# A change to a kernel

A Trainium2 kernel in raw Bass. Each change is traced through the code before it is run; then its result is given, and at the end why.

## The inputs

From the reference program:

~~~python
kernel_name = 'mk_adaln_ffn_d2_seqx_r4_0c89f5'
~~~

The reference program's inputs, by name, type and shape:

~~~text
x: float32 [4, 512, 512]
fside_BxSxS_0: float32 [4, 512, 512]
cond_512: float32 [4, 128]
L0_cond_w: float32 [512]
L0_cond_u: float32 [512]
L0_ffn_gate_w: float32 [8, 512]
L0_ffn_router_bias: float32 [8]
L0_ffn_W1: float32 [8, 512, 352]
L0_ffn_W3: float32 [8, 512, 352]
L0_ffn_W2: float32 [8, 352, 512]
L0_ffn_sw1: float32 [704, 512]
L0_ffn_sw3: float32 [704, 512]
L0_ffn_sw2: float32 [512, 704]
L1_cond_w: float32 [512]
L1_cond_u: float32 [512]
L1_ffn_gate_w: float32 [14, 512]
L1_ffn_cls_w: float32 [14, 512]
L1_ffn_extra_scale: float32 [14]
L1_ffn_extra_bias: float32 [14]
L1_ffn_wg: float32 [14, 352, 512]
L1_ffn_wu: float32 [14, 352, 512]
L1_ffn_wd: float32 [14, 512, 352]
L1_ffn_sg: float32 [704, 512]
L1_ffn_su: float32 [704, 512]
L1_ffn_sd: float32 [512, 704]
~~~

## The kernel

This version passes the check below. Parts that the changes do not touch are left out, as marked.

~~~python
from contextlib import ExitStack
import numpy as np
import concourse.bass as bass
from concourse import mybir
P = 128
B, T, D = 4, 512, 512
N = B * T
NT = N // P
C = D // P
F = 352
FC = -(-F // P)
EXPERTS = (8, 14)
K = 2
SLOTS = tuple(N * K // P + e for e in EXPERTS)
UP = C * 2 * F
WC = UP + FC * D
PIECES = ((0, UP // 2), (UP // 2, UP), (UP, WC))
NP, UPP = len(PIECES), 2
UP_PIECES, DOWN_PIECES = range(UPP), range(UPP, NP)
EM, SM = max(EXPERTS), max(SLOTS)
LAYERS = len(EXPERTS)
NW = LAYERS * B * C
AHEAD_X = 4
E30 = float(np.float32(np.exp(np.float32(30.0))))
def build(nc, x, kt, cond, wdec, ub, gates, bias, scale1, wts, out):
    f32, i32, f32r = mybir.dt.float32, mybir.dt.int32, mybir.dt.float32r
    ALU, ACT, AX = mybir.AluOpType, mybir.ActivationFunctionType, mybir.AxisListType
    ds = bass.ds
    ctx = ExitStack()
    with ctx:
        def sb(name, shape, dt=f32):
            return ctx.enter_context(nc.sbuf_tensor(name, shape, dt))
        def ps(name):
            return ctx.enter_context(nc.psum_tensor(name, [P, 512], f32))
        def sem(name):
            return ctx.enter_context(nc.semaphore(name))
        base_d = nc.dram_tensor("base_d", [N + P, D], f32, kind="Internal").ap()
        x1_d = nc.dram_tensor("x1_d", [N + P, D], f32, kind="Internal").ap()
        acc_d = (x1_d, out)
        xacc = sb("xacc", [P, NT, D])
        ratio = sb("ratio", [P, B, C, T])
        raw = sb("raw", [P, WC])
# ... lines 43 to 45 left out
        before = sb("before", [P, P])
# ... lines 47 to 65 left out
        wl = sb("wl", [P, LAYERS, C])
        ul = sb("ul", [P, NW])
        dec = sb("dec", [P, LAYERS, B, C])
        osc = sb("osc", [P, LAYERS, B, C])
        tf = sb("tf", [P, B])
        dfac, sfac = sb("dfac", [P, B]), sb("sfac", [P, B])
        gw = [sb("gw0", [P, C, EXPERTS[0]]), sb("gw1", [P, C, 2 * EXPERTS[1]])]
        biasb = [sb(f"biasb{l}", [P, EXPERTS[l]]) for l in range(LAYERS)]
        scaleb = sb("scaleb", [P, EXPERTS[1]])
        iota_e = sb("iota_e", [P, EM])
        rows_j = sb("rows_j", [P, NT])
# ... lines 77 to 94 left out
        def in_slot(l):
            n = SLOTS[l]
            return flat_ratio[:, K * NT * P:K * NT * (P + 2 * n)].rearrange("p (k a s) -> p k a s", k=K * NT, a=2)
        slot_w = sb("slot_w", [P, SM])
        slot_f = sb("slot_f", [P, 2, SM])
        slot_i = sb("slot_i", [P, SM], i32)
        CHANGED, ORD, UPCODE, DOWNCODE, OTHER, BUF = range(6)
# ... lines 102 to 107 left out
        XT, GT, Y, LG = ps("XT"), ps("GT"), ps("Y"), ps("LG")
# ... lines 109 to 141 left out
        wkv = sem("wkv")
# ... lines 143 to 147 left out
        U = [0, 2 * NT + SLOTS[0]]
        X = [0, 2 * NT + SLOTS[0]]
        V = [0, NT + SLOTS[0]]
        W = [0, 3 * NP]
        def static_buffer(m):
            return WC if m // NP % 3 == 1 else 0
        PARTS = {0: (("fin", 1),), 1: (("x", 0),), 2: (("fin", 2),), 3: (("x", 1),), 4: (("fin", 3),),
                 5: (("x", 2),), 7: (("fin", 4), ("x", 3))}
        LAST = {0: (("fin", 1), ("fin", 2), ("fin", 3))}
        AHEAD = 5
        def parts(b, k):
            table = LAST if b == B - 1 else PARTS
            before_k = sum(len(table.get(i, ())) for i in range(k))
            return [(kind, j, b * 8 + (AHEAD + before_k + n)) for n, (kind, j) in enumerate(table.get(k, ()))]
        block = ctx.enter_context(nc.Block())
        @block.sync
        def _(sp):
            def load_w(l, e, p, loaded):
                lo, hi = PIECES[p]
                sp.dma_start(raw[:, lo:hi], wts[l][ds(e, 1), :, lo:hi].rearrange("e p n -> (e p) n")).then_inc(loaded[p], 16)
            def load_x(l, t):
                sp.dma_start(xacc[:, t, :], (x, x1_d)[l][t * P:(t + 1) * P, :]).then_inc(xacc_in[t], 16)
            def store_base(l, t, q):
                sp.wait_ge(xT_sb, q + (2 * NT * l + 1))
                sp.dma_start(base_d[t * P:(t + 1) * P, :], btok[t % 2][:, :]).then_inc(base_out[t % 2], 16)
            def store_acc(l, t):
                sp.wait_ge(y_added, NT * l + t + 2)
                sp.dma_start(acc_d[l][t * P:(t + 1) * P, :], xacc[:, t, :]).then_inc(acc_out, 16)
            def load_ahead(l, s, pieces):
                changed = sp.value_load(tab[0:1, CHANGED, ds(s, 1)])
                with sp.If(changed > 0):
                    o = sp.value_load(tab[0:1, ORD, ds(s, 1)], min_val=0, max_val=EM - 1)
                    e = sp.value_load(chosen[0:1, ds(o + 2, 1)], min_val=0, max_val=EXPERTS[l] - 1)
                    for p in pieces:
                        sp.wait_ge(ex_lo[l], o * NP + (p + 2))
                        load_w(l, e, p, ex_in[l])
            for l in range(LAYERS):
                E, NS = EXPERTS[l], SLOTS[l]
# ... lines 186 to 233 left out
                load_ahead(l, 0, UP_PIECES)
                with sp.Fori(0, NS - 1) as s:
                    load_ahead(l, s, DOWN_PIECES)
                    load_ahead(l, s + 1, UP_PIECES)
# ... lines 238 to 242 left out
        def _(pool):
# ... lines 244 to 253 left out
            def iota(dst, pattern, base=0, by_row=0):
                nc.gpsimd.iota(dst, pattern, base=base, channel_multiplier=by_row,
                               allow_small_or_imprecise_dtypes=True).then_inc(consts, 1)
# ... lines 257 to 262 left out
            iota(spare1[:, :], [[1, 1]], N + 1, 1)
            def clamp(n, par):
                pool.wait_ge(exp_k, n + 1)
                pool.sem_inc(pool_on, 1)
                nc.gpsimd.tensor_scalar(ek[par][:, :], ek[par][:, :], E30, None, ALU.min).then_inc(min_k, 1)
                pool.wait_ge(exp_u, n + 1)
                pool.sem_inc(pool_on, 1)
                nc.gpsimd.tensor_scalar(euk[par][:, :], euk[par][:, :], E30, None, ALU.min).then_inc(min_u, 1)
            def products(n, par, load=True):
                pool.wait_ge(min_k, n + 1)
                if not (isinstance(n, int) and n == 0):
                    pool.wait_ge(wkv, n)
                nc.gpsimd.tensor_tensor(ekv[:, :], ek[par][:, :], kb[par][:, :], ALU.mult).then_inc(kv, 1)
                pool.wait_ge(min_u, n + 1)
                nc.gpsimd.tensor_tensor(eukv[:, :], euk[par][:, :], kb[par][:, :], ALU.mult).then_inc(ukv, 1)
                if load:
                    pool.wait_ge(ukv, n + 1)
                    pool.wait_ge(kv, n + 1)
                    pool.dma_start(kb[par][:, :], kt[ds(n + 2, 1), :, :].rearrange("n p t -> (n p) t")).then_inc(k_in[par], 16)
            def add_den(n, par):
                pool.wait_ge(min_u, n + 1)
                pool.wait_ge(den_sum, n + 1)
                nc.gpsimd.tensor_tensor(rec[:, :], rec[:, :], euk[par][:, :], ALU.add).then_inc(den, 1)
            def add_num(n):
                pool.wait_ge(num_sum, n + 1)
                pool.wait_ge(ukv, n + 1)
                nc.gpsimd.tensor_tensor(fwd[:, :], fwd[:, :], eukv[:, :], ALU.add).then_inc(num, 1)
            def gather(l, s):
                if s < AHEAD_X:
                    pool.wait_ge(slots_known, l + 1)
                    pool.wait_ge(x_lo, V[l] + NT)
                    pool.wait_ge(xT_ps, X[l] + 2 * NT)
                    for par in range(2):
                        pool.wait_ge(base_out[par], 16 * (NT // 2) * (l + 1))
                else:
                    pool.wait_ge(xT_ps, X[l] + 2 * NT + s - AHEAD_X + 1)
                if l == 0 and s == 0:
                    pool.wait_ge(spare_zero, 48)
                nc.gpsimd.indirect_dma_start(xs[s % AHEAD_X], None, base_d[:, :],
                                             bass.IndirectOffsetOnAxis(ap=slot_i[:, s:s + 1], axis=0)).then_inc(xs_in[s % AHEAD_X], 16)
            def add_rows(l, s):
                pool.wait_ge(y_copied, l * SLOTS[0] + s + 1)
                if s == 0:
                    pool.wait_ge(acc_out, 16 * NT * (l + 1))
                if l or s:
                    pool.wait_ge(y_out, 16 * (l * SLOTS[0] + s))
                nc.gpsimd.indirect_dma_start(acc_d[l][:, :], bass.IndirectOffsetOnAxis(ap=slot_i[:, s:s + 1], axis=0),
                                             yb[s % 2][:, :], None, compute_op=ALU.add).then_inc(y_out, 16)
            clamp(0, 0)
            for n in range(NW // 2):
                products(n, n % 2)
                add_den(n, n % 2)
                add_num(n)
                clamp(n + 1, (n + 1) % 2)
            for l in range(LAYERS):
                NS = SLOTS[l]
                for s in range(AHEAD_X):
                    gather(l, s)
                for s in range(NS):
                    if s + AHEAD_X < NS:
                        gather(l, s + AHEAD_X)
                    if s:
                        add_rows(l, s - 1)
                    n = NW // 2 + (s - 2) // 2
                    if l == 0 and 2 <= s < 2 + NW:
                        if s % 2 == 0:
                            products(n, n % 2, load=n + 2 < NW)
                            add_den(n, n % 2)
                        else:
                            add_num(n)
                            if n + 1 < NW:
                                clamp(n + 1, (n + 1) % 2)
                add_rows(l, NS - 1)
            o = pool.value_load(tab[0:1, ORD, NS - 1:NS], min_val=0, max_val=EM - 1)
            for p in range(NP):
                pool.wait_ge(ex_in[LAYERS - 1][p], o * 16 + 32)
                pool.sem_inc(raw_landed, 1)
        @block.scalar
        def _(act):
            def exps(n, par):
                act.wait_ge(k_in[par], 16 * (n // 2 + 1) if isinstance(n, int) else n * 8 + (16 - 8 * par))
                if not (isinstance(n, int) and n < 2):
                    act.wait_ge(wkv, n - 1)
                nc.scalar.activation(ek[par][:, :], kb[par][:, :], ACT.Exp).then_inc(exp_k, 1)
                nc.scalar.activation(euk[par][:, :], kb[par][:, :], ACT.Exp, bias=ul[:, ds(n, 1)]).then_inc(exp_u, 1)
            def part(l, kind, t, j, q):
                if kind == "x":
                    act.wait_ge(xT_ps, q + (X[l] + 1))
                    if t >= 4:
                        act.wait_ge(x_lo, t + (V[l] - 3))
                    nc.scalar.activation(bT[j], XT[:, :], ACT.Tanh, scale=0.5).then_inc(xT_sb, 1)
                else:
                    act.wait_ge(xT_ps, q + (X[l] + 1))
                    par = j % 2
                    if t >= 2:
                        act.wait_ge(base_out[par], 16 * (l * NT // 2 + t // 2))
                    elif l:
                        act.wait_ge(y_out, 16 * SLOTS[0])
                    nc.scalar.activation(btok[par][:, :], XT[:, :], ACT.Copy).then_inc(xT_sb, 1)
            def split_tile(l, t, j):
                act.wait_ge(bT_sb, t + (NT * l + 1))
                if t >= 2:
                    act.wait_ge(h3_ps, t * 2 + (U[l] - 1))
                elif l:
                    act.wait_ge(h3_ps, U[l])
                nc.scalar.activation(xTh[j % 2][:, :], bT[j % 4], ACT.Copy).then_inc(x_hi, 1)
            def tanh(u, par):
                act.wait_ge(h1_ps, u + 1)
                nc.scalar.activation(g[par][:, 0:F], h1[par][:, 0:F], ACT.Tanh, scale=0.5).then_inc(tanh_sb, 1)
            def split_g(u):
                act.wait_ge(gT_ps, u + 1)
                nc.scalar.activation(gTh[:, :], GT[:, 0:FC * P], ACT.Copy).then_inc(gT_hi, 1)
            def split_slot(l, s, par):
                act.wait_ge(xT_ps, s + (X[l] + 2 * NT + 1))
                if isinstance(s, int) and s == 0:
                    act.wait_ge(h3_ps, U[l] + 2 * NT - 2)
                else:
                    act.wait_ge(h3_ps, s + (U[l] + 2 * NT - 1))
                nc.scalar.activation(xTh[par][:, :], XT[:, :], ACT.Copy).then_inc(x_hi, 1)
            def copy_y(l, s, par, first=False):
                act.wait_ge(unit_done, U[l] + 2 * NT + s + 1)
                if first:
                    act.wait_ge(base_out[par], 16 * (NT // 2) * (l + 1))
                    act.wait_ge(slots_known, l + 1)
                else:
                    act.wait_ge(y_out, 16 * l * SLOTS[0] + 16 * (s - 1))
                nc.scalar.activation(yb[par][:, :], Y[:, :], ACT.Copy, scale=slot_w[:, ds(s, 1)]).then_inc(y_copied, 1)
            def static_hi(m):
                p, (lo, hi), at = m % NP, PIECES[m % NP], static_buffer(m)
                act.wait_ge(dw_in[p], 16 * (m // NP + 1))
                nc.scalar.activation(w_hi[:, at + lo:at + hi], raw[:, lo:hi], ACT.Copy).then_inc(dw_hi, 1)
            def changed(s):
                return act.value_load(tab[0:1, CHANGED, ds(s, 1)])
            def split_w(l, s, pieces, is_changed):
                with act.If(is_changed > 0):
                    o = act.value_load(tab[0:1, ORD, ds(s, 1)], min_val=0, max_val=EM - 1)
                    at = act.value_load(tab[0:1, OTHER, ds(s, 1)], min_val=0, max_val=WC)
                    for p in pieces:
                        lo, hi = PIECES[p]
                        act.wait_ge(ex_in[l][p], o * 16 + 16)
                        act.sem_inc(act_on, 1)
                        nc.scalar.activation(w_hi[:, ds(at + lo, hi - lo)], raw[:, lo:hi], ACT.Copy).then_inc(ex_hi[l], 1)
            act.wait_ge(wkv_p_in, 48)
            nc.scalar.activation(wl[:, :, :], wl[:, :, :], ACT.Exp).then_inc(astep, 1)
# ... lines 407 to 410 left out
            for n in range(2):
                exps(n, n)
            for l in range(LAYERS):
                NS = SLOTS[l]
# ... lines 415 to 420 left out
                else:
                    for m in range(NP):
                        static_hi(m)
                    exps(2, 0)
                    for t in range(2):
                        part(l, "x", t, t, t)
                    for m in range(NP, 2 * NP - 1):
                        static_hi(m)
                    exps(3, 1)
                    for t in range(2, 4):
                        part(l, "x", t, t, t)
                    static_hi(2 * NP - 1)
                    exps(4, 0)
                split_tile(l, 0, 0)
                part(l, "fin", 0, 0, 4)
# ... lines 436 to 439 left out
                def batch(b):
                    for k in range(8):
                        u = b * 8 + (U[l] + k)
                        last = b == B - 1
                        todo = parts(b, k)
                        if k == 7 and not last:
                            split_tile(l, b * 4 + 4, 4)
                        split_g(u)
                        if k in (0, 2, 4):
                            split_tile(l, b * 4 + (1 + k // 2), 1 + k // 2)
                        if k == 7 and not last:
                            kind, j, q = todo[0]
                            part(l, kind, b * 4 + 4, j, q)
                        if not (last and k == 7):
                            tanh(u + 1, (k + 1) % 2)
                        for kind, j, q in (todo[1:] if k == 7 else todo):
                            part(l, kind, b * 4 + (j if kind == "fin" else 4 + j), j, q)
                        if l == 0 and k % 2 == 0 and not last:
                            exps(b * C + (C + k // 2 + 1), (k // 2 + 1) % 2)
                        if last and k == 0:
                            route(l)
                def route(l):
                    n = NT * EXPERTS[l]
                    act.wait_ge(rt_dve, 3 * l + 1)
                    if l == 0:
                        nc.scalar.activation(rB[:, 0:n], rA[:, 0:n], ACT.Tanh, scale=0.5).then_inc(rt_act, 1)
                    else:
                        nc.scalar.activation(rB[:, 0:n].rearrange("p (t e) -> p t e", t=NT),
                                             rA[:, 0:2 * n].rearrange("p (t e) -> p t e", t=NT)[:, :, EM:], ACT.Tanh, scale=0.5).then_inc(rt_act, 1)
                        act.wait_ge(rt_dve, 6)
                        nc.scalar.activation(rB[:, 0:n], rB[:, 0:n], ACT.Exp).then_inc(rt_act, 1)
                for b in range(B):
                    batch(b)
                act.wait_ge(unit_done, U[l] + 2 * NT - 1)
                for m in range(2 * NP, 3 * NP):
                    static_hi(W[l] + m)
                for s in range(2):
                    split_slot(l, s, s)
                u0 = U[l] + 2 * NT
                tanh(u0, 0)
                def slot(s, par, up=True, ahead=True, first=False):
                    here = changed(s)
                    if up:
                        next_one = changed(s + 1)
                    split_g(s + u0)
                    split_w(l, s, DOWN_PIECES, here)
                    if up:
                        tanh(s + (u0 + 1), 1 - par)
                        split_w(l, s + 1, UP_PIECES[:1], next_one)
                    if ahead:
                        split_slot(l, s + 2, par)
                    if up:
                        split_w(l, s + 1, UP_PIECES[1:], next_one)
                    copy_y(l, s, par, first)
                split_w(l, 0, UP_PIECES, changed(0))
                for s in range(2):
                    slot(s, s, first=True)
                if l == 0:
                    with act.Fori(0, NW // 4 - 1) as i:
                        for k in range(4):
                            slot(i * 4 + (2 + k), k % 2)
                            if k % 2 == 0:
                                exps(i * 2 + (NW // 2 + 1 + k // 2), (k // 2 + 1) % 2)
                    for k in range(4):
                        slot(2 + NW - 4 + k, k % 2)
                        if k == 0:
                            exps(NW - 1, 1)
                    done = 2 + NW
                else:
                    done = 2
                with act.Fori(done // 2, NS // 2 - 1) as i:
                    for k in range(2):
                        slot(i * 2 + k, k)
                slot(NS - 2, 0, ahead=False)
                slot(NS - 1, 1, up=False, ahead=False)
        @block.vector
        def _(dve):
            done = {"n": 0}
            def link(ins):
                done["n"] += 1
                ins.then_inc(step, 1)
                dve.wait_ge(step, done["at"] + done["n"])
            done["at"] = 0
            def enter(i, per_round):
                done["base"], done["outer"], done["n"] = done["n"], done["at"], 0
                done["at"] = i * per_round + done["base"]
            def leave(rounds, per_round):
                assert done["n"] == per_round, done["n"]
                done["at"], done["n"] = done["outer"], done["base"] + rounds * per_round
            flat_dec = dec[:, :, :, :].rearrange("p l b c -> p (l b c)")
            flat_osc = osc[:, :, :, :].rearrange("p l b c -> p (l b c)")
            WKV_LINKS = 5
            def wkv_part(n, par, q, part):
                dec_n, osc_n = flat_dec[:, ds(n, 1)], flat_osc[:, ds(n, 1)]
                if part in (1, 3):
                    src = ek[par] if part == 1 else ekv
                    if part == 1:
                        if not (isinstance(n, int) and n == 0):
                            dve.wait_ge(wkv, n)
                        dve.wait_ge(min_k, n + 1)
                    else:
                        dve.wait_ge(den_sum, n + 1)
                        dve.wait_ge(kv, n + 1)
                    nc.vector.tensor_tensor_scan(fwd[:, :], dec_n.to_broadcast([P, T]), src[:, :], 0.0, ALU.mult, ALU.add)
                    link(nc.vector.tensor_tensor_scan(bwd[:, 0:T][:, ::-1], dec_n.to_broadcast([P, T]),
                                                      src[:, ::-1], 0.0, ALU.mult, ALU.add))
                elif part == 2:
                    nc.vector.scalar_tensor_tensor(rec[:, :], bwd[:, 1:T + 1], dec_n, fwd[:, :], ALU.mult, ALU.add).then_inc(den_sum, 1)
                elif part == 4:
                    nc.vector.scalar_tensor_tensor(fwd[:, :], bwd[:, 1:T + 1], dec_n, fwd[:, :], ALU.mult, ALU.add).then_inc(num_sum, 1)
                elif part in (5, 6):
                    if part == 5:
                        dve.wait_ge(den, n + 1)
                        link(nc.vector.tensor_scalar(rec[:, :], rec[:, :], 1e-8, None, ALU.max))
                    half = slice((part - 5) * T // 2, (part - 4) * T // 2)
                    link(nc.vector.reciprocal(rec[:, half], rec[:, half]))
                else:
                    dve.wait_ge(num, n + 1)
                    nc.vector.scalar_tensor_tensor(flat_ratio[:, ds(q * T, T)], fwd[:, :], osc_n, rec[:, :],
                                                   ALU.mult, ALU.mult).then_inc(wkv, 1)
            def finish(l, t, b, j):
                dve.wait_ge(xT_sb, use_x(t, b, j) + (2 * NT * l + 1))
                if l == 0:
                    dve.wait_ge(wkv, b * C + C)
                else:
                    dve.wait_ge(wkv, NW)
                nc.vector.scalar_tensor_tensor(bT[j].rearrange("p (c t) -> p c t", c=C), bT[j].rearrange("p (c t) -> p c t", c=C), 1.0,
                                               ratio[:, ds(b, 1), :, j * P:(j + 1) * P].rearrange("p a c t -> p (a c) t"),
                                               ALU.add, ALU.mult).then_inc(bT_sb, 1)
            def use_x(t, b, j):
                if t < 4:
                    return t
                return (b - 1) * 8 + (AHEAD + (1, 3, 5, 7)[j])
            def split_tile(l, t, j):
                dve.wait_ge(x_hi, t + (V[l] + 1))
                nc.vector.tensor_tensor(xTl[j % 2][:, :], bT[j % 4], xTh[j % 2][:, :].bitcast(f32), ALU.subtract).then_inc(x_lo, 1)
            def split_slot(l, s, par):
                dve.wait_ge(x_hi, s + (V[l] + NT + 1))
                nc.vector.tensor_tensor(xTl[par][:, :], XT[:, :], xTh[par][:, :].bitcast(f32), ALU.subtract).then_inc(x_lo, 1)
            def split_g(u):
                dve.wait_ge(gT_hi, u + 1)
                nc.vector.tensor_tensor(gTl[:, :], GT[:, 0:FC * P], gTh[:, :].bitcast(f32), ALU.subtract).then_inc(gT_lo, 1)
            def static_lo(m):
                p, (lo, hi), at = m % NP, PIECES[m % NP], static_buffer(m)
                dve.wait_ge(dw_hi, m + 1)
                nc.vector.tensor_tensor(w_lo[:, at + lo:at + hi], raw[:, lo:hi],
                                        w_hi[:, at + lo:at + hi].bitcast(f32), ALU.subtract).then_inc(dw_lo, 1)
            def changed(s):
                return dve.value_load(tab[0:1, CHANGED, ds(s, 1)])
            def split_w(l, s, pieces, is_changed):
                with dve.If(is_changed > 0):
                    o = dve.value_load(tab[0:1, ORD, ds(s, 1)], min_val=0, max_val=EM - 1)
                    at = dve.value_load(tab[0:1, OTHER, ds(s, 1)], min_val=0, max_val=WC)
                    for p in pieces:
                        lo, hi = PIECES[p]
                        dve.wait_ge(ex_hi[l], o * NP + (p + 1))
                        nc.vector.tensor_tensor(w_lo[:, ds(at + lo, hi - lo)], raw[:, lo:hi],
                                                w_hi[:, ds(at + lo, hi - lo)].bitcast(f32), ALU.subtract).then_inc(ex_lo[l], 1)
            def gate(u, par):
                dve.wait_ge(tanh_sb, u + 1)
                link(nc.vector.scalar_tensor_tensor(g[par][:, 0:F], g[par][:, 0:F], 1.0, h1[par][:, 0:F], ALU.add, ALU.mult))
                dve.wait_ge(h3_ps, u + 1)
                nc.vector.scalar_tensor_tensor(g[par][:, 0:F], g[par][:, 0:F], 0.5, h3[par][:, 0:F], ALU.mult, ALU.mult).then_inc(g_sb, 1)
            def add_shared(l, t):
                dve.wait_ge(unit_done, U[l] + 2 * t + 2)
                dve.wait_ge(xacc_in[t], 16 * (l + 1))
                nc.vector.tensor_tensor(xacc[:, t, :], xacc[:, t, :], Y[:, :], ALU.add).then_inc(y_added, 1)
            v3 = lambda l, a: a[:, 0:NT * EXPERTS[l]].rearrange("p (t e) -> p t e", t=NT)
            wide = lambda l, a: a[:, :].rearrange("p (t a) -> p t a", a=1).to_broadcast([P, NT, EXPERTS[l]])
            row = lambda l, a: a[:, 0:EXPERTS[l]].rearrange("p (a e) -> p a e", a=1).to_broadcast([P, NT, EXPERTS[l]])
            def route_scores(l):
                E = EXPERTS[l]
                n = NT * E
                a3, b3, c3 = v3(l, rA), v3(l, rB), v3(l, rC)
                dve.wait_ge(logits, NT * (l + 1))
                if l == 0:
                    dve.wait_ge(spare_zero, 48)
                    nc.vector.tensor_copy(rA[:, 0:n], LG[:, 0:n]).then_inc(rt_dve, 1)
                    dve.wait_ge(rt_act, 1)
                    link(nc.vector.tensor_scalar(b3, b3, 0.5, 0.5, ALU.mult, ALU.add))
                    link(nc.vector.tensor_tensor(a3, b3, row(0, biasb[0]), ALU.add))
                else:
                    both3 = rA[:, 0:2 * n].rearrange("p (t e) -> p t e", t=NT)
                    nc.vector.tensor_copy(rA[:, 0:2 * n], LG[:, 0:2 * n]).then_inc(rt_dve, 1)
                    dve.wait_ge(rt_act, 2)
                    link(nc.vector.scalar_tensor_tensor(b3, b3, 1.0, both3[:, :, E:], ALU.add, ALU.mult))
                    link(nc.vector.scalar_tensor_tensor(b3, b3, 0.5, both3[:, :, 0:E], ALU.mult, ALU.mult))
                    link(nc.vector.scalar_tensor_tensor(rB[:, 0:n], rB[:, 0:n], -1.0, rB[:, 0:n], ALU.mult, ALU.max))
                    link(nc.vector.tensor_reduce(m16[0][:, :], b3, AX.X, ALU.max))
                    nc.vector.tensor_tensor(b3, b3, wide(1, m16[0]), ALU.subtract).then_inc(rt_dve, 2)
                    dve.wait_ge(rt_act, 3)
                    link(nc.vector.tensor_reduce(m16[0][:, :], b3, AX.X, ALU.add))
                    link(nc.vector.reciprocal(m16[1][:, :], m16[0][:, :]))
                    link(nc.vector.tensor_tensor(b3, b3, wide(1, m16[1]), ALU.mult))
                    link(nc.vector.tensor_tensor(a3, b3, row(1, biasb[1]), ALU.add))
                    link(nc.vector.tensor_tensor(c3, b3, row(1, scaleb), ALU.mult))
                    link(nc.vector.tensor_scalar(rB[:, 0:n], rC[:, 0:n], 1.0, None, ALU.add))
            def route_choose(l, j):
# ... lines 638 to 641 left out
                link(nc.vector.tensor_tensor(c3, c3, row(l, iota_e), ALU.add))
                link(nc.vector.tensor_reduce(m16[1][:, :], c3, AX.X, ALU.min))
                link(nc.vector.tensor_tensor(v3(l, oh[j]), row(l, iota_e), wide(l, m16[1]), ALU.is_equal))
                if j + 1 < K:
# ... lines 646 to 658 left out
            def place_tables(l):
                E, NS = EXPERTS[l], SLOTS[l]
# ... lines 661 to 671 left out
                link(nc.vector.tensor_tensor_scan(ends[:, 0:E], ones[:, 0:E], ntiles[:, 0:E], 0.0, ALU.mult, ALU.add))
                link(nc.vector.tensor_scalar(counts[:, 0:E], ntiles[:, 0:E], 1.0, None, ALU.min))
                link(nc.vector.tensor_tensor_scan(filled[:, 0:E], ones[:, 0:E], counts[:, 0:E], 0.0, ALU.mult, ALU.add))
                NO = EM + 2
                ro = rD[:, 0:NO * E].rearrange("p (s e) -> p s e", s=NO)
                link(nc.vector.tensor_tensor(ro, by_slot(NO), over(filled, NO), ALU.is_gt))
                link(nc.vector.tensor_reduce(rB[:, 0:NO], ro, AX.X, ALU.add))
                nc.vector.tensor_scalar(chosen[:, :], rB[:, 0:NO], float(E - 1), None, ALU.min)
                rs = rD[:, 0:NS * E].rearrange("p (s e) -> p s e", s=NS)
                link(nc.vector.tensor_tensor(rs, by_slot(NS), over(ends, NS), ALU.is_gt))
# ... lines 682 to 684 left out
                order, changed = tabf[:, ORD, 0:NS], tabf[:, CHANGED, 0:NS]
                link(nc.vector.tensor_scalar(order, rB[:, 0:NS], filled[:, E - 1:E], None, ALU.min))
                nc.vector.memset(tabf[:, CHANGED, 0:1], 0.0)
                link(nc.vector.tensor_tensor(tabf[:, CHANGED, 1:NS], tabf[:, ORD, 1:NS], tabf[:, ORD, 0:NS - 1], ALU.subtract))
# ... lines 689 to 700 left out
            def place_tokens(l):
                E = EXPERTS[l]
# ... lines 703 to 716 left out
            def each(a, n):
                return a[:, :].rearrange("p (k a) -> p k a", a=1).to_broadcast([P, K * NT, n])
            def mark_rows(l):
                link(nc.vector.tensor_tensor(in_row, iota_q[:, :].rearrange("p (a q) -> p a q", a=1).to_broadcast([P, K * NT, P]),
                                             each(row_q, P), ALU.is_equal))
            def mark_slots(l):
                NS = SLOTS[l]
# ... lines 724 to 729 left out
            def know_slots(l):
                NS = SLOTS[l]
# ... lines 732 to 745 left out
            dve.wait_ge(astep, 3)
            link(nc.vector.tensor_scalar(tf[:, :], tf[:, :], 0.5, 0.5, ALU.mult, ALU.add))
            nc.vector.tensor_scalar(dfac[:, :], tf[:, :], 0.5, 0.5, ALU.mult, ALU.add)
            link(nc.vector.tensor_scalar(sfac[:, :], tf[:, :], 0.1, 0.4, ALU.mult, ALU.add))
            over_c = lambda a: a[:, :].rearrange("p (b a) -> p b a", a=1).to_broadcast([P, B, C])
            for l in range(LAYERS):
                nc.vector.tensor_tensor(dec[:, l, :, :], over_c(dfac),
                                        wl[:, l, :].rearrange("p (a c) -> p a c", a=1).to_broadcast([P, B, C]), ALU.mult)
                last = nc.vector.tensor_copy(osc[:, l, :, :], over_c(sfac))
            link(last)
            for c in range(C):
                for part in range(1, 8):
                    wkv_part(c, c % 2, c, part)
                for m in (range(NP), range(NP, 2 * NP - 1), range(2 * NP - 1, 2 * NP), ())[c]:
                    static_lo(m)
                if c == 0:
                    dve.wait_ge(consts, 12)
                    nc.vector.tensor_scalar(seg[:, :, :], seg[:, :, :], 1.0, None, ALU.min)
            turns = [range(2 * i, 2 * (i + 1)) for i in range(14)] + [range(0)] * 2
            for l in range(LAYERS):
                NS = SLOTS[l]
                if l == 0:
                    dve.wait_ge(params_in, 80)
                else:
                    dve.wait_ge(wkv, NW)
                    for m in range(NP):
                        static_lo(W[l] + m)
                finish(l, 0, 0, 0)
                split_tile(l, 0, 0)
                gate(U[l], 0)
                if l:
                    for m in range(NP, 2 * NP):
                        static_lo(W[l] + m)
                def wkv_turn(b, turn):
                    for i in turns[turn]:
                        c = i // 7
                        wkv_part(b * C + (C + c), c % 2, b * C + (C + c), i % 7 + 1)
                def batch(b):
                    last = b == B - 1
                    for k in range(8):
                        u = b * 8 + (U[l] + k)
                        if k == 7 and not last:
                            finish(l, b * 4 + 4, b + 1, 0)
                        split_g(u)
                        if k == 7 and not last:
                            split_tile(l, b * 4 + 4, 4)
                        for kind, j, q in parts(b, k):
                            if kind == "fin" and j < 4:
                                finish(l, b * 4 + j, b, j)
                        if l == 0 and not last:
                            wkv_turn(b, 2 * k)
                        if not (last and k == 7):
                            gate(u + 1, (k + 1) % 2)
                        if k in (0, 2, 4):
                            split_tile(l, b * 4 + (1 + k // 2), 1 + k // 2)
                        if k % 2:
                            add_shared(l, b * 4 + k // 2)
                        if l == 0 and not last:
                            wkv_turn(b, 2 * k + 1)
                        if last and k == 0:
                            route_scores(l)
                        if last and k in (0, 1):
                            route_choose(l, k)
                        if last and k == 2:
                            place_tables(l)
                        if last and k == 3:
                            place_tokens(l)
                        if last and k == 4:
                            mark_rows(l)
                        if last and k == 5:
                            mark_slots(l)
                        if last and k == 6:
                            know_slots(l)
                for b in range(B):
                    batch(b)
                for m in range(2 * NP, 3 * NP):
# ... lines 822 to 825 left out
                gate(u0, 0)
                def slot(s, par, n=None, q=None, first=False, mid=(), end=()):
                    here, next_one = changed(s), changed(s + 1)
                    split_g(s + u0)
                    split_w(l, s, DOWN_PIECES, here)
                    for part in mid:
                        wkv_part(n, first, q, part)
                    gate(s + (u0 + 1), 1 - par)
                    split_w(l, s + 1, UP_PIECES[:1], next_one)
                    if not (isinstance(s, int) and s + 2 >= NS):
                        split_slot(l, s + 2, par)
                    split_w(l, s + 1, UP_PIECES[1:], next_one)
                    for part in end:
                        wkv_part(n, first, q, part)
                split_w(l, 0, UP_PIECES, changed(0))
                for s in range(2):
                    slot(s, s)
                if l == 0:
                    halves_of_unit = (dict(mid=(1,), end=(2, 3, 4)), dict(mid=(5,), end=(6, 7)))
                    per = 4 + 2 * WKV_LINKS
                    with dve.Fori(0, NW // 4 - 1) as i:
                        enter(i, per)
                        for k in range(4):
                            slot(i * 4 + (2 + k), k % 2, i * 2 + (NW // 2 + k // 2), i * 2 + k // 2, k // 2, **halves_of_unit[k % 2])
                    leave(NW // 4 - 1, per)
                    for k in range(4):
                        n = NW - 2 + k // 2
                        slot(2 + NW - 4 + k, k % 2, n, n - NW // 2, k // 2, **halves_of_unit[k % 2])
                    start = 2 + NW
                else:
                    start = 2
                rounds = NS // 2 - 1 - start // 2
                with dve.Fori(0, rounds) as i:
                    enter(i, 2)
                    for k in range(2):
                        slot(i * 2 + (start + k), k)
                leave(rounds, 2)
                slot(NS - 2, 0)
                split_g(NS - 1 + u0)
                split_w(l, NS - 1, DOWN_PIECES, changed(NS - 1))
        @block.tensor
        def _(pe):
            def part(l, kind, t, j, q):
                if q == 0:
                    if l:
                        pe.wait_ge(x_lo, V[l])
                else:
                    pe.wait_ge(xT_sb, q + 2 * NT * l)
                if kind == "x":
                    pe.wait_ge(xacc_in[t], 16 * (l + 1))
                    src = xacc[:, t, :]
                else:
                    n = EXPERTS[0] if l == 0 else 2 * EXPERTS[1]
                    pe.wait_ge(bT_sb, t + (NT * l + 1))
                    src = bT[j % 4]
                    for c in range(C):
                        last = nc.tensor.matmul(LG[:, ds(t * n, n)], src[:, c * P:(c + 1) * P], gw[l][:, c, :], start=(c == 0), stop=(c == C - 1))
                    last.then_inc(logits, 1)
                for c in range(C):
                    last = nc.tensor.transpose(XT[:, c * P:(c + 1) * P], src[:, c * P:(c + 1) * P], ident[:, :])
                last.then_inc(xT_ps, 1)
            def up(par, xpar, buf):
                for ps_, off, s in ((h1, 0, h1_ps), (h3, F, h3_ps)):
                    for c in range(C):
                        at = buf * WC + c * 2 * F + off
                        hi, lo = (a[xpar][:, c * P:(c + 1) * P] for a in (xTh, xTl))
                        nc.tensor.matmul(ps_[par][:, 0:F], hi, w_hi[:, at:at + F], start=(c == 0), stop=False)
                        nc.tensor.matmul(ps_[par][:, 0:F], hi, w_lo[:, at:at + F], start=False, stop=False)
                        last = nc.tensor.matmul(ps_[par][:, 0:F], lo, w_hi[:, at:at + F], start=False, stop=(c == C - 1))
                    last.then_inc(s, 1)
            def transpose_g(u, par):
                pe.wait_ge(g_sb, u + 1)
                for j in range(FC):
                    last = nc.tensor.transpose(GT[:, j * P:(j + 1) * P], g[par][:, j * P:(j + 1) * P], ident[:, :])
                last.then_inc(gT_ps, 1)
            def down(u, buf, first, last_of):
                at = lambda j: buf * WC + UP + j * D
                for j in range(FC):
                    hi = gTh[:, j * P:(j + 1) * P]
                    nc.tensor.matmul(Y[:, :], hi, w_hi[:, at(j):at(j) + D], start=(first and j == 0), stop=False)
                    nc.tensor.matmul(Y[:, :], hi, w_lo[:, at(j):at(j) + D], start=False, stop=False)
                pe.wait_ge(gT_lo, u + 1)
                for j in range(FC):
                    last = nc.tensor.matmul(Y[:, :], gTl[:, j * P:(j + 1) * P], w_hi[:, at(j):at(j) + D],
                                            start=False, stop=(last_of and j == FC - 1))
                last.then_inc(unit_done, 1)
            def transpose_slot(l, s, at):
                pe.wait_ge(xs_in[at], (s - at) * (16 // AHEAD_X) + (16 + 16 * (l * SLOTS[0] // AHEAD_X)))
                if isinstance(s, int) and s == 0:
                    pe.wait_ge(xT_sb, 2 * NT * (l + 1))
                else:
                    pe.wait_ge(x_lo, s + (V[l] + NT))
                for c in range(C):
                    last = nc.tensor.transpose(XT[:, c * P:(c + 1) * P], xs[at][:, c * P:(c + 1) * P], ident[:, :])
                last.then_inc(xT_ps, 1)
            pe.wait_ge(consts, 12)
            pe.wait_ge(params_in, 80)
            for l in range(LAYERS):
                NS = SLOTS[l]
# ... lines 925 to 929 left out
                def weights(n):
                    pe.wait_ge(dw_lo, W[l] + n)
                def shared_up(u, k, t):
                    if k % 2 == 0:
                        pe.wait_ge(x_lo, t + (V[l] + 1))
                    up(k % 2, k // 2 % 2, k % 2)
                def batch(b):
                    last = b == B - 1
                    for k in range(8):
                        u = b * 8 + (U[l] + k)
                        todo = parts(b, k)
                        if last and k == 7:
                            pe.wait_ge(rt_dve, 3 if l == 0 else 8)
                            NS = SLOTS[l]
                            for i in range(K * NT):
                                done = nc.tensor.matmul(LG[:, 0:2 * NS], in_row[:, i, :], in_slot(l)[:, i, :, :].rearrange("p a s -> p (a s)"),
                                                        start=(i == 0), stop=(i == K * NT - 1))
                            done.then_inc(rt_pe, 1)
                        transpose_g(u, k % 2)
                        if k == 7 and not last:
                            kind, j, q = todo[0]
                            part(l, kind, b * 4 + 4, j, q)
                        if k == 0:
                            weights(NP + UPP)
                        if not (last and k == 7):
                            shared_up(u + 1, k + 1, b * 4 + (k + 1) // 2)
                        if k % 2 == 0:
                            if l and k == 0:
                                pe.wait_ge(y_copied, SLOTS[0])
                            pe.wait_ge(y_added, b * 4 + (NT * l + k // 2 + 1))
                        weights(2 * NP)
                        pe.wait_ge(gT_hi, u + 1)
                        down(u, k % 2, k % 2 == 0, k % 2 == 1)
                        for kind, j, q in (todo[1:] if k == 7 else todo):
                            part(l, kind, b * 4 + (j if kind == "fin" else 4 + j), j, q)
                        if last and k == 1:
                            pe.wait_ge(rt_dve, 2 if l == 0 else 7)
                            n = NT * EXPERTS[l]
                            nc.tensor.matmul(LG[:, 0:n], before[:, :], both[:, 0:n], start=True, stop=True)
                            nc.tensor.matmul(LG[:, 256:256 + n], ones[:, :], both[:, 0:n], start=True, stop=True).then_inc(rt_pe, 1)
# ... lines 970 to 975 left out
                u0 = U[l] + 2 * NT
                def load(row, s):
                    return pe.value_load(tab[0:1, row, ds(s, 1)])
                def slot_up(s, par, code):
# ... lines 980 to 985 left out
                    with pe.Else():
# ... lines 987 to 990 left out
                        with pe.Else():
                            pe.sem_inc(h1_ps, 1)
                            pe.sem_inc(h3_ps, 1)
                def slot(s, k, ahead=True, first=False):
                    par = k % 2
                    code = load(DOWNCODE, s)
                    if ahead:
                        ahead_code = load(UPCODE, s + 2)
                        transpose_slot(l, s + 2, (k + 2) % AHEAD_X)
                    if first:
                        pe.wait_ge(y_added, NT * (l + 1) + 1)
                    else:
                        pe.wait_ge(y_copied, s + SLOTS[0] * l)
                    pe.wait_ge(gT_hi, s + (u0 + 1))
                    with pe.If(code > BUF1):
                        pe.wait_ge(ex_lo[l], code & (BUF1 - 1))
                        pe.sem_inc(pe_on, 1)
                        down(s + u0, 1, True, True)
                    with pe.Else():
                        with pe.If(code > 0):
                            pe.wait_ge(ex_lo[l], code & (BUF1 - 1))
                            pe.sem_inc(pe_on, 1)
                            down(s + u0, 0, True, True)
                        with pe.Else():
                            pe.wait_ge(gT_lo, s + (u0 + 1))
                            pe.sem_inc(unit_done, 1)
                    if not (isinstance(s, int) and s == NS - 1):
                        transpose_g(s + (u0 + 1), 1 - par)
                    if ahead:
                        slot_up(s + 2, par, ahead_code)
# ... lines 1021 to 1034 left out
def pack_experts(up, gate, down):
    e = up.shape[0]
    both = np.concatenate([gate, up], axis=2).reshape(e, C, P, 2 * F).transpose(0, 2, 1, 3).reshape(e, P, UP)
    padded = np.zeros((e, FC * P, D), np.float32)
    padded[:, :F] = down
    low = padded.reshape(e, FC, P, D).transpose(0, 2, 1, 3).reshape(e, P, FC * D)
    return np.ascontiguousarray(np.concatenate([both, low], axis=2))
def kernel(x, fside_BxSxS_0, cond_512, L0_cond_w, L0_cond_u, L0_ffn_gate_w, L0_ffn_router_bias, L0_ffn_W1,
# ... lines 1043 to 1049 left out
    rep = lambda v, n: np.ascontiguousarray(np.broadcast_to(np.tile(a(v), n), (P, n * a(v).size)))
# ... lines 1051 to 1074 left out
    ap = {n: nc.dram_tensor(f"in_{n}", v.shape, mybir.dt.float32, kind="ExternalInput").ap() for n, v in ins.items()}
    out = nc.dram_tensor("out_x", (N + P, D), mybir.dt.float32, kind="ExternalOutput").ap()
# ... lines 1077 to 1081 left out
~~~

## The check

Each version is built for the chip and then run in the instruction-level simulator with its race detector on. The run must end, and the outputs must be finite and agree with the reference within bounds. A version can fail by a data race, a semaphore race, a deadlock, NaN or inf, wrong values, a read of memory that it has not written, or a refusal by the build. The simulator fills memory that was never written with NaN and refuses most reads of bytes that still belong to an earlier tile.

## Change 1, to the kernel above

~~~diff
--- before.py
+++ after.py
@@ -21,6 +21,10 @@
 LAYERS = len(EXPERTS)
 NW = LAYERS * B * C
 AHEAD_X = 4
+SLOT_UNITS = (NT * 2 + EXPERTS[0] - 4) // 4
+SLOT_ROUNDS = SLOT_UNITS // 2
+LATE = (3, 2, 2)
+assert NW // 2 + SLOT_UNITS + sum(LATE) == NW and SLOT_UNITS % 2
 E30 = float(np.float32(np.exp(np.float32(30.0))))
 def build(nc, x, kt, cond, wdec, ub, gates, bias, scale1, wts, out):
     f32, i32, f32r = mybir.dt.float32, mybir.dt.int32, mybir.dt.float32r
@@ -323,16 +327,23 @@
                         gather(l, s + AHEAD_X)
                     if s:
                         add_rows(l, s - 1)
-                    n = NW // 2 + (s - 2) // 2
-                    if l == 0 and 2 <= s < 2 + NW:
-                        if s % 2 == 0:
+                    n, k = NW // 2 + (s - 2) // 4, (s - 2) % 4
+                    if l == 0 and 2 <= s < 2 + 4 * SLOT_UNITS:
+                        if k == 0:
                             products(n, n % 2, load=n + 2 < NW)
+                        elif k == 1:
                             add_den(n, n % 2)
-                        else:
+                        elif k == 2:
                             add_num(n)
-                            if n + 1 < NW:
-                                clamp(n + 1, (n + 1) % 2)
+                            clamp(n + 1, (n + 1) % 2)
                 add_rows(l, NS - 1)
+                if l == 0:
+                    for n in range(NW - sum(LATE), NW):
+                        products(n, n % 2, load=n + 2 < NW)
+                        add_den(n, n % 2)
+                        add_num(n)
+                        if n + 1 < NW:
+                            clamp(n + 1, (n + 1) % 2)
             o = pool.value_load(tab[0:1, ORD, NS - 1:NS], min_val=0, max_val=EM - 1)
             for p in range(NP):
                 pool.wait_ge(ex_in[LAYERS - 1][p], o * 16 + 32)
@@ -456,6 +467,9 @@
                             part(l, kind, b * 4 + (j if kind == "fin" else 4 + j), j, q)
                         if l == 0 and k % 2 == 0 and not last:
                             exps(b * C + (C + k // 2 + 1), (k // 2 + 1) % 2)
+                        for n, at in enumerate(((0, 0), (0, 3), (0, 6), (1, 0), (1, 4), (2, 0)), NW - sum(LATE) + 1):
+                            if l and at == (b, k):
+                                exps(n, n % 2)
                         if last and k == 0:
                             route(l)
                 def route(l):
@@ -495,21 +509,22 @@
                 for s in range(2):
                     slot(s, s, first=True)
                 if l == 0:
-                    with act.Fori(0, NW // 4 - 1) as i:
-                        for k in range(4):
-                            slot(i * 4 + (2 + k), k % 2)
-                            if k % 2 == 0:
-                                exps(i * 2 + (NW // 2 + 1 + k // 2), (k // 2 + 1) % 2)
+                    with act.Fori(0, SLOT_ROUNDS) as i:
+                        for k in range(8):
+                            slot(i * 8 + (2 + k), k % 2)
+                            if k % 4 == 0:
+                                exps(i * 2 + (NW // 2 + 1 + k // 4), (k // 4 + 1) % 2)
                     for k in range(4):
-                        slot(2 + NW - 4 + k, k % 2)
+                        slot(2 + 8 * SLOT_ROUNDS + k, k % 2)
                         if k == 0:
-                            exps(NW - 1, 1)
-                    done = 2 + NW
+                            exps(NW // 2 + SLOT_UNITS, 1)
+                    done = 2 + 4 * SLOT_UNITS
                 else:
                     done = 2
-                with act.Fori(done // 2, NS // 2 - 1) as i:
-                    for k in range(2):
-                        slot(i * 2 + k, k)
+                if l:
+                    with act.Fori(done // 2, NS // 2 - 1) as i:
+                        for k in range(2):
+                            slot(i * 2 + k, k)
                 slot(NS - 2, 0, ahead=False)
                 slot(NS - 1, 1, up=False, ahead=False)
         @block.vector
@@ -562,7 +577,7 @@
                 if l == 0:
                     dve.wait_ge(wkv, b * C + C)
                 else:
-                    dve.wait_ge(wkv, NW)
+                    dve.wait_ge(wkv, NW // 2 + b * C + C)
                 nc.vector.scalar_tensor_tensor(bT[j].rearrange("p (c t) -> p c t", c=C), bT[j].rearrange("p (c t) -> p c t", c=C), 1.0,
                                                ratio[:, ds(b, 1), :, j * P:(j + 1) * P].rearrange("p a c t -> p (a c) t"),
                                                ALU.add, ALU.mult).then_inc(bT_sb, 1)
@@ -761,13 +776,15 @@
                 if c == 0:
                     dve.wait_ge(consts, 12)
                     nc.vector.tensor_scalar(seg[:, :, :], seg[:, :, :], 1.0, None, ALU.min)
+            def late_turns(b, turn):
+                todo = LATE[b] * 7
+                return range(todo * min(turn, 14) // 14, todo * min(turn + 1, 14) // 14)
             turns = [range(2 * i, 2 * (i + 1)) for i in range(14)] + [range(0)] * 2
             for l in range(LAYERS):
                 NS = SLOTS[l]
                 if l == 0:
                     dve.wait_ge(params_in, 80)
                 else:
-                    dve.wait_ge(wkv, NW)
                     for m in range(NP):
                         static_lo(W[l] + m)
                 finish(l, 0, 0, 0)
@@ -777,9 +794,13 @@
                     for m in range(NP, 2 * NP):
                         static_lo(W[l] + m)
                 def wkv_turn(b, turn):
-                    for i in turns[turn]:
-                        c = i // 7
-                        wkv_part(b * C + (C + c), c % 2, b * C + (C + c), i % 7 + 1)
+                    if l == 0:
+                        first, parts_of = b * C + C, turns[turn]
+                    else:
+                        first, parts_of = NW - sum(LATE[b:]), late_turns(b, turn)
+                    for i in parts_of:
+                        n = first + i // 7
+                        wkv_part(n, n % 2, n - l * NW // 2, i % 7 + 1)
                 def batch(b):
                     last = b == B - 1
                     for k in range(8):
@@ -792,7 +813,7 @@
                         for kind, j, q in parts(b, k):
                             if kind == "fin" and j < 4:
                                 finish(l, b * 4 + j, b, j)
-                        if l == 0 and not last:
+                        if not last:
                             wkv_turn(b, 2 * k)
                         if not (last and k == 7):
                             gate(u + 1, (k + 1) % 2)
@@ -800,7 +821,7 @@
                             split_tile(l, b * 4 + (1 + k // 2), 1 + k // 2)
                         if k % 2:
                             add_shared(l, b * 4 + k // 2)
-                        if l == 0 and not last:
+                        if not last:
                             wkv_turn(b, 2 * k + 1)
                         if last and k == 0:
                             route_scores(l)
@@ -841,25 +862,23 @@
                 for s in range(2):
                     slot(s, s)
                 if l == 0:
-                    halves_of_unit = (dict(mid=(1,), end=(2, 3, 4)), dict(mid=(5,), end=(6, 7)))
-                    per = 4 + 2 * WKV_LINKS
-                    with dve.Fori(0, NW // 4 - 1) as i:
+                    quarter = (dict(mid=(1,), end=(2,)), dict(mid=(3,), end=(4,)), dict(mid=(5,)), dict(mid=(6,), end=(7,)))
+                    per = 2 * (4 + WKV_LINKS)
+                    with dve.Fori(0, SLOT_ROUNDS) as i:
                         enter(i, per)
-                        for k in range(4):
-                            slot(i * 4 + (2 + k), k % 2, i * 2 + (NW // 2 + k // 2), i * 2 + k // 2, k // 2, **halves_of_unit[k % 2])
-                    leave(NW // 4 - 1, per)
+                        for k in range(8):
+                            slot(i * 8 + (2 + k), k % 2, i * 2 + (NW // 2 + k // 4), i * 2 + k // 4, k // 4, **quarter[k % 4])
+                    leave(SLOT_ROUNDS, per)
                     for k in range(4):
-                        n = NW - 2 + k // 2
-                        slot(2 + NW - 4 + k, k % 2, n, n - NW // 2, k // 2, **halves_of_unit[k % 2])
-                    start = 2 + NW
-                else:
-                    start = 2
-                rounds = NS // 2 - 1 - start // 2
-                with dve.Fori(0, rounds) as i:
-                    enter(i, 2)
-                    for k in range(2):
-                        slot(i * 2 + (start + k), k)
-                leave(rounds, 2)
+                        n = NW // 2 + SLOT_UNITS - 1
+                        slot(2 + 8 * SLOT_ROUNDS + k, k % 2, n, n - NW // 2, 0, **quarter[k])
+                else:
+                    rounds = NS // 2 - 2
+                    with dve.Fori(0, rounds) as i:
+                        enter(i, 2)
+                        for k in range(2):
+                            slot(i * 2 + (2 + k), k)
+                    leave(rounds, 2)
                 slot(NS - 2, 0)
                 split_g(NS - 1 + u0)
                 split_w(l, NS - 1, DOWN_PIECES, changed(NS - 1))
~~~

### Trace

1. Hunks, in order.
   - Constants: `SLOT_UNITS`, `SLOT_ROUNDS`, `LATE`, and an assert.
   - Pool slot loop: one unit per four slots instead of two. A late loop follows `add_rows(l, NS - 1)` when l is 0. Semaphores: kv, ukv, den, num, min_k, min_u, k_in.
   - Act batch: late `exps` in layer 1 (ek, euk, kb).
   - Act slots: rounds of eight, and the leftover Fori only for l=1.
   - DVE `finish`: the threshold becomes `NW // 2 + b * C + C`.
   - DVE: `late_turns` is added and the layer-1 `wait_ge(wkv, NW)` removed.
   - DVE `wkv_turn`/`batch`: run in both layers.
   - DVE slots: units in quarters, new `per`, new tails.

2. Constants. NT=16, NW=32, SLOTS=(40, 46). SLOT_UNITS = (32+8-4)//4 = 9 and SLOT_ROUNDS = 4. 16+9+7 = 32 and 9 is odd, so the assert holds. Layer 0's slots run units 16..24, and the late part runs 25..31.

3. Slot coverage in layer 0.
   - Act: 0,1; Fori gives 2..33; the tail gives 34..37; then 38 and 39. The dropped Fori would have been (19, 19), which is empty.
   - DVE: 0,1; 2..33; 34..37; `slot(NS - 2, 0)` is 38; then `split_g` of 39.
   - Layer 1 on DVE: rounds = 23-2 = 21, slots 2..43, then 44 and 45, as before. On act, Fori(1, 22) gives the same range.
   
   No slot is lost or doubled.

4. Link count: `per = 2 * (4 + WKV_LINKS)` is 18. A round has 8 gates with one link each. Each unit links once in part 1, once in part 3, twice in part 5 and once in part 6, so two units give 10. The sum is 18, and `leave` asserts exactly that. The tail continues from base + 72.

5. Do the `exps` cover every unit once, with the right parity?
   - Prologue: 0..4. Layer-0 batches: 5..16.
   - Rounds: i*2+17 (par 1) and i*2+18 (par 0), so 17..24. Tail: 25, par 1.
   - Layer 1: `enumerate(..., NW - sum(LATE) + 1)` starts at 26 and gives 26..31 with n%2.
   
   The k_in threshold for n=17 in a register is 136+8 = 144 = 16*9, equal to the integer form. For n=26 it is 16*14, met by the load that products(24) issues (`load=n + 2 < NW`). The load of 31 comes from products(29). Complete.

6. Slot phase: can pool, act and DVE wait in a ring? Take unit n, whose first slot is s.
   - Pool iteration s does products(n), needing `wkv >= n` from part 7 of unit n-1 at the end of DVE slot s-1. That slot needs gather(s+1), issued at pool iteration s-3, and copies whose `y_out` comes from earlier iterations.
   - DVE slot s: part 1 needs min_k n+1, from clamp(n) at pool s-2, fed by `exps` after act slot s-4. Part 2 follows.
   - Pool s+1: add_den waits den_sum from DVE slot s. DVE slot s+1: part 3 waits kv from pool s. Part 4 gives num_sum.
   - Pool s+2: add_num, then clamp(n+1), which needs `exps(n+1)` after act slot s, itself waiting wkv n.
   - DVE slot s+2: part 5 waits den from pool s+1. Slot s+3: part 7 waits num from pool s+2.
   - add_rows(s+1) in pool s+2 needs copy_y(s+1), whose wait is y_out 16*s, given by pool iteration s.
   
   Every wait points backward. The last unit, n=24 at slots 34..37, ends with clamp(25), fed by exps(25) after act slot 34.

7. Spreading a unit over four slots: can its buffers be overwritten midway?
   - fwd and bwd: part 3 waits `den_sum` before overwriting what part 2 read. Part 1 waits `wkv, n` before overwriting what part 7 read.
   - rec: part 5 waits den, and the links of parts 5 and 6 order the max and both reciprocal halves before part 7.
   - ekv and eukv: products(n) waits wkv n.
   - ek/euk[par]: `act.wait_ge(wkv, n - 1)` covers all readers of unit n-2.
   - Slot bodies between the parts write g, xTl, gTl and w_lo under other names.

8. Late units on DVE. Batch 0: first = 32-7 = 25, 21 parts. Batch 1: 28, 14 parts. Batch 2: 30, 14 parts. q = n-16 runs 9..15. late_turns(0, t) is range(21t//14, 21(t+1)//14): t=0 gives {0}, t=1 gives {1,2}, t=4 gives {6}, t=5 gives {7,8}, t=9 gives {13,14}, t=13 gives {19,20}. Turns 14 and 15 are empty. All parts run once.

9. Late ring, by values.
   - Unit 25: clamp(25) is done in layer 0. Pool runs products(25), then waits den_sum 26 from batch 0, turn 1. The wait stands after the last layer-0 add_rows, and the next gathers need layer-1 routing, so nothing owed is held back.
   - Unit 25 ends at turn 4 (k=2). exps(26) at (0,0) needs wkv 25, which is already there.
   - Unit 26 begins at turn 5 and needs clamp(26): exps(26) precedes. It ends at turn 9 (k=4).
   - exps(27) at (0,3) needs wkv 26, reached at k=2. Unit 27 begins at turn 9 (k=4).
   - exps(28) at (0,6) needs wkv 27, reached at k=4. Unit 28 begins at batch 1, turn 0, and ends at turn 6 (k=3).
   - exps(29) at (1,0) needs wkv 28, reached at batch 0, k=6. Unit 29 begins at turn 7 (k=3).
   - exps(30) at (1,4) needs wkv 29, reached at k=3. Unit 30 begins batch 2.
   - exps(31) at (2,0) needs wkv 30. Unit 31 begins at turn 7.
   
   Pool's late loop gives clamp up to 31 and stops at `n + 1 < NW`. No ring.

10. `finish` with smaller thresholds. b=0 needs 20 and b=1 needs 24 (batch 0, k=7); 25 units are issued by then. b=2 needs 28 at batch 1, k=7; units to 27 end in batch 0. b=3 needs 32 at batch 2, k=7; unit 31 ends at turn 13, which is k=6. As DVE runs its own parts, a threshold ahead of its program order would hang; none is.

11. The removed `wait_ge(wkv, NW)`: what else did it cover? static_lo uses w_hi, w_lo and raw under `dw_hi`. The ratio read has its own wait in `finish`. Part 1 of unit 25 waits wkv 25.

12. Ratio shares bytes with in_slot. in_slot(0) covers columns 4096..6656, and unit q=8 writes 4096..4608. The reading matmuls end before know_slots' results are used; the old version wrote that area in the same phase, so the new order only delays it. In layer 1, in_slot(1) covers 4096..7040, and mark_rows comes at batch 3, k=4. By then `finish` of b=3 has waited for wkv 32 and reads at k=0. Late units write only before that.

13. Could routing scratch share wkv buffers? The allocations are partly left out. Late units end before batch 3, where routing starts, and layer-0 batches 0..2 already run wkv beside the same work.

14. Python: `wkv_turn` is called within the iteration that defines it, so `l` is current. The act enumerate's `n` and `at` are local. Operands and engines are unchanged in kind. Loop bodies double in slots; no printed limit is crossed.

15. Weighing: no fault is found. The riskiest new access is act's overwrite of ek/euk by late `exps` during layer 1, closed by `act.wait_ge(wkv, n - 1)`; next is the ratio read in `finish`, closed by the new threshold. Unseen waits on wkv in left-out lines remain a small risk. The forecast is a pass.

Verdict before the run: it passes the check (chance of passing: 84 in 100).

### Result

The version passed the check. It also gave the right result on a Trainium2 chip.

## Why change 1 passed

A near version deadlocked:

~~~text
DeadlockException: Deadlock detected!
simulate(): machine quiescent with 45 timeline(s) still parked — deadlock:
  core 0 I-14655: parked on SemWait { wait: SyncWait { sync_type: semaphore, id: 160, ant_name: Some("bT_sb"), wait_mode: sem_ge_imm, wait_value: Some(29), wait_reg: None }, receive_overhead_ns: 29 }
  core 0 I-1823: parked on SemWait { wait: SyncWait { sync_type: semaphore, id: 179, ant_name: Some("slots_known"), wait_mode: sem_ge_imm, wait_value: Some(2), wait_reg: None }, receive_overhead_ns: 8 }
  core 0 I-507: parked on SemWait { wait: SyncWait { sync_type: semaphore, id: 157, ant_name: Some("xT_sb"), wait_mode: sem_ge_i
~~~

From that version to this one:

~~~diff
--- before.py
+++ after.py
@@ -779,5 +779,5 @@
             def late_turns(b, turn):
                 todo = LATE[b] * 7
-                return range(todo * min(turn, 15) // 15, todo * min(turn + 1, 15) // 15)
+                return range(todo * min(turn, 14) // 14, todo * min(turn + 1, 14) // 14)
             turns = [range(2 * i, 2 * (i + 1)) for i in range(14)] + [range(0)] * 2
             for l in range(LAYERS):
@@ -864,5 +864,5 @@
                 if l == 0:
                     quarter = (dict(mid=(1,), end=(2,)), dict(mid=(3,), end=(4,)), dict(mid=(5,)), dict(mid=(6,), end=(7,)))
-                    per = 2 * (4 * 2 + WKV_LINKS) - 8
+                    per = 2 * (4 + WKV_LINKS)
                     with dve.Fori(0, SLOT_ROUNDS) as i:
                         enter(i, per)
~~~

The tightest place is the first `finish` of the last batch in layer 1. DVE calls `finish(l, b*4 + 4, b + 1, 0)` at the start of k == 7 of batch 2, and its new wait is `NW // 2 + b * C + C` = 16 + 12 + 4 = 32. DVE itself raises `wkv` to 32, by part 7 of unit 31. That part must therefore precede the wait in DVE's own program order.

With `todo * min(turn, 14) // 14`, 14 parts give one part per turn. Part index 13 lands in turn 13, at k = 6, ahead of the wait.

The near version's divisor 15 gives turn 14 the range 14 * 14 // 15 = 13 to 14. Turn 14 is issued in k = 7 after that `finish`, so DVE waited for 32 with `wkv` at 31. Its message fits: `bT_sb` at 29 is tile 12 of layer 1 (16 + 12 + 1), exactly the increment this `finish` owes. The parked `slots_known` 2 is the layer-1 routing that follows, likely Pool's gather.

Batches 0 and 1 had slack under either divisor: at their k = 7 the waits are 24 and 28, and 25 and 28 units are already done when each batch begins. The rule comes from the code: an in-order engine cannot wait on its own later increment.

The trace in hindsight. The forecast was right. Step 10 decided it: b = 3 needs 32 and "unit 31 ends at turn 13, which is k=6"; step 8 supplied the empty turns 14 and 15. The near run settles that the k = 7 boundary is the fragile one, although step 15 named the `exps` overwrite as riskiest instead. Step 13 rested on allocations that are left out, and step 12 leaned partly on the body of `know_slots`, also left out; the pass supports both without proving them.

To carry over. When a wait is loosened to a count that the same engine raises later in its queue, and the work is spread over turns, compute the turn of the last part for each batch and check that it is issued before the wait.
